# A change to a kernel

A Trainium2 kernel in raw Bass. Each change is traced through the code before it is run; then its result is given, and at the end why.

## The inputs

The reference program's inputs, by name, type and shape:

~~~text
L0_attn_a_x: float32 [8, 256, 128]
L0_attn_a_W_in: float32 [128, 512]
L0_attn_a_W_xproj: float32 [256, 96]
L0_attn_a_W_dt: float32 [64, 256]
L0_attn_a_b_dt: float32 [256]
L0_attn_a_A_log: float32 [256, 16]
L0_attn_a_D: float32 [256]
L0_attn_a_W_out: float32 [256, 128]
L0_attn_b_Wq: float32 [128, 128]
L0_attn_b_Wk: float32 [128, 128]
L0_attn_b_Wv: float32 [128, 128]
L0_attn_b_conv_q: float32 [128, 4]
L0_attn_b_conv_k: float32 [128, 4]
L0_attn_b_conv_v: float32 [128, 4]
L0_attn_b_W_init: float32 [1, 16, 8, 8]
L0_attn_b_ln_gamma: float32 [8]
L0_attn_b_ln_beta: float32 [8]
L0_attn_b_Wg: float32 [128, 128]
L0_attn_b_Wo: float32 [128, 128]
L0_ffn_router_w: float32 [8, 128]
L0_ffn_router_b: float32 [8]
L0_ffn_lang_w: float32 [4, 128]
L0_ffn_lang_b: float32 [4]
L0_ffn_w1: float32 [8, 128, 512]
L0_ffn_b1: float32 [8, 512]
L0_ffn_w2: float32 [8, 512, 128]
L0_ffn_b2: float32 [8, 128]
L1_attn_a_Wq: float32 [128, 32]
L1_attn_a_bq: float32 [32]
L1_attn_a_Wk: float32 [128, 32]
L1_attn_a_bk: float32 [32]
L1_attn_a_Wv: float32 [128, 32]
L1_attn_a_bv: float32 [32]
L1_attn_a_Wg: float32 [128, 32]
L1_attn_a_bg: float32 [32]
L1_attn_a_Wo: float32 [32, 128]
L1_attn_a_bo: float32 [128]
L1_attn_b_Wq: float32 [128, 128]
L1_attn_b_bq: float32 [128]
L1_attn_b_Wl: float32 [128, 32]
L1_attn_b_bl: float32 [32]
L1_attn_b_Wk: float32 [32, 128]
L1_attn_b_bk: float32 [128]
L1_attn_b_Wv: float32 [32, 128]
L1_attn_b_bv: float32 [128]
L1_attn_b_Wo: float32 [128, 128]
L1_attn_b_bo: float32 [128]
L1_ffn_wqkv: float32 [2, 128, 1536]
L1_ffn_q_scale: float32 [2, 64]
L1_ffn_k_scale: float32 [2, 64]
L1_ffn_wo: float32 [2, 512, 128]
L1_ffn_ln_g: float32 [2, 128]
L1_ffn_ln_b: float32 [2, 128]
L1_ffn_w1: float32 [2, 128, 682]
L1_ffn_b1: float32 [2, 682]
L1_ffn_w2: float32 [2, 341, 128]
L1_ffn_b2: float32 [2, 128]
L2_attn_a_in_proj_w: float32 [128, 512]
L2_attn_a_conv_w: float32 [256, 1, 4]
L2_attn_a_conv_b: float32 [256]
L2_attn_a_x_proj_w: float32 [256, 96]
L2_attn_a_dt_proj_w: float32 [64, 256]
L2_attn_a_dt_proj_b: float32 [256]
L2_attn_a_A_log: float32 [256, 16]
L2_attn_a_D: float32 [256]
L2_attn_a_out_proj_w: float32 [256, 128]
L2_attn_b_Wq: float32 [128, 128]
L2_attn_b_bq: float32 [128]
L2_attn_b_Wk: float32 [128, 128]
L2_attn_b_bk: float32 [128]
L2_attn_b_Wv: float32 [128, 128]
L2_attn_b_bv: float32 [128]
L2_attn_b_Wo: float32 [128, 128]
L2_attn_b_bo: float32 [128]
L2_ffn_gate_w: float32 [8, 128]
L2_ffn_w1: float32 [8, 128, 352]
L2_ffn_w2: float32 [8, 352, 128]
L2_ffn_w3: float32 [8, 128, 352]
L3_attn_a_qkv_w: float32 [384, 128]
L3_attn_a_proj_w: float32 [128, 128]
L3_attn_a_proj_b: float32 [128]
L3_attn_b_norm1_w: float32 [128]
L3_attn_b_norm2_w: float32 [128]
L3_attn_b_g_wq: float32 [128, 128]
L3_attn_b_g_kv_down: float32 [128, 32]
L3_attn_b_g_k_up: float32 [32, 32]
L3_attn_b_g_v_up: float32 [32, 32]
L3_attn_b_g_wo: float32 [128, 128]
L3_attn_b_l_wq: float32 [128, 128]
L3_attn_b_l_wk: float32 [128, 32]
L3_attn_b_l_wv: float32 [128, 32]
L3_attn_b_l_wo: float32 [128, 128]
L3_ffn_slot_init: float32 [64, 128]
L3_ffn_w1: float32 [256, 64]
L3_ffn_b1: float32 [64]
L3_ffn_w2: float32 [64, 64]
L3_ffn_b2: float32 [64]
L3_ffn_tau: float32 [1]
L3_ffn_Wih: float32 [384, 128]
L3_ffn_Whh: float32 [384, 128]
L3_ffn_bih: float32 [384]
L3_ffn_bhh: float32 [384]
L3_ffn_wq: float32 [128, 32]
L3_ffn_bq: float32 [32]
L3_ffn_wk: float32 [128, 32]
L3_ffn_bk: float32 [32]
L3_ffn_wv: float32 [128, 128]
L3_ffn_bv: float32 [128]
L3_ffn_ln_g: float32 [128]
L3_ffn_ln_b: float32 [128]
L3_ffn_wvp: float32 [128, 128]
L3_ffn_bvp: float32 [128]
L3_ffn_wo: float32 [128, 128]
L3_ffn_bo: float32 [128]
~~~

## The kernel

This version passes the check below. Parts that the changes do not touch are left out, as marked.

~~~python
from contextlib import ExitStack
import collections
import numpy as np
import concourse.bass as bass
from concourse import mybir
ALU = mybir.AluOpType
ACT = mybir.ActivationFunctionType
F32 = mybir.dt.float32
BF16 = mybir.dt.bfloat16
AX = mybir.AxisListType.X
P = 128
BATCHES, TOKENS = 8, 256
N_STREAMS = 4
PER_STREAM = BATCHES // N_STREAMS
COLS = PER_STREAM * TOKENS
TILES = COLS // P
BANK = 512
# ... lines 18 to 39 left out
def constants():
# ... lines 41 to 55 left out
    half = np.arange(0, hd, 2, dtype=f)
# ... lines 57 to 93 left out
def rotations():
    out, f, ch = {}, np.float32, np.arange(P)
    c_q, c_k, half = ch // HEADS8, ch % 32 // 4, ch % 64 // 32
# ... lines 97 to 109 left out
def by_channel(w, swap=0):
    heads = w.reshape(w.shape[0], -1, HD8)
# ... lines 112 to 130 left out
                       "w2": k_tiles(p[n + "w2"].reshape(-1, P))}
# ... lines 132 to 147 left out
            f"w1{d}": p[n + "w1"][d], f"w2{d}": k_tiles(p[n + "w2"][d]), f"b2{d}": as_cols(p[n + "b2"][d]),
# ... lines 149 to 165 left out
                       "w2": np.concatenate([k_tiles(p[n + "w2"][i]) for i in range(e)], 1)}
# ... lines 167 to 194 left out
def over(ap, shape):
    return ap.broadcast_to(shape)
# ... lines 197 to 199 left out
class Engine:
    def __init__(self, engine):
        self.engine, self.free, self.passed = engine, 0.0, {}
    def wait_ge(self, sem, value):
        if self.passed.get(sem.name, 0) < value:
            self.passed[sem.name] = value
            self.engine.wait_ge(sem, value)
    def delay(self, function):
        return 0.0
class Tensor(Engine):
    STEP, SPAN, ENOUGH = 30, 3413.3, 0.37
    def __init__(self, engine):
        super().__init__(engine)
        self.ends, self.at, self.known = [[0.0] * 4 for _ in range(4)], 0.0, 0.0
        self.span, self.used, self.clock = 0, collections.Counter(), 0.5
# ... lines 215 to 233 left out
        self.free = self.known = max(max(row) for row in self.ends)
    def matmul(self, out, lhsT, rhs, start=True, stop=True, **kw):
        n, m = cols(out), lhsT.shape[-1]
        self.spend(out, rhs, max(4 * n / 2.4, 2 * m / 1.2) + 15 if rhs.dtype == F32 else max(n / 2.4, m / 2.0) + 5)
        return self.engine.matmul(out, lhsT, rhs, start=start, stop=stop, **kw)
# ... lines 239 to 250 left out
    def activation(self, out, src, function, **kw):
        if function not in self.IN_EVERY_TABLE and self.table_of(function) != self.table:
            self.table = self.table_of(function)
            self.free += self.SWITCH
            if self.table == self.LN_EXP:
                self.engine.add_instruction(mybir.InstLoadActFuncSet(
                    name=self.nc.get_next_instruction_name(), act_func_set_id=self.LN_EXP_TABLE))
        self.free += 175 + 0.833 * cols(out) + 200 * ("accum_out" in kw)
        self.free += 90 * sum(k in kw and not isinstance(kw[k], float) for k in ("bias", "scale"))
        return self.engine.activation(out, src, function, **kw)
class Vector(Engine):
    fixed, per_col = 150, 1 / 0.96
    def spend(self, out, factor=1.0):
        self.free += self.fixed + factor * self.per_col * cols(out)
    def tensor_tensor(self, out, a, b, op):
        self.spend(out, 1.6 if cols(out) >= BANK and a.space == b.space else 1.0)
        return self.engine.tensor_tensor(out, a, b, op)
    def tensor_scalar(self, out, src, *args):
        self.spend(out)
        return self.engine.tensor_scalar(out, src, *args)
    def scalar_tensor_tensor(self, out, *args):
        self.spend(out)
        return self.engine.scalar_tensor_tensor(out, *args)
# ... lines 274 to 279 left out
    def tensor_reduce(self, out, src, axis, op, **kw):
        self.spend(src)
        return self.engine.tensor_reduce(out, src, axis, op, **kw)
    def tensor_tensor_reduce(self, out, *args):
        self.spend(out)
        return self.engine.tensor_tensor_reduce(out, *args)
# ... lines 286 to 299 left out
class Sync(Engine):
    ISSUE, FIXED, PER_BYTE = 410, 1500, 1 / 150
    def __init__(self, engine):
        super().__init__(engine)
        self.queues = 0.0
# ... lines 305 to 310 left out
class Program:
    def __init__(self, engine, steps, parent=None):
        self.engine, self.steps, self.parent = engine, steps, parent
        self.got, self.key, self.function, self.inner = None, None, None, 0
class Core:
    def __init__(self, nc, ctx):
        self.nc, self.ctx = nc, ctx
        self.engines = {"pe": Tensor(nc.tensor), "act": Scalar(nc.scalar), "dve": Vector(nc.vector),
                        "pool": Pool(nc.gpsimd), "sp": Sync(nc.sync)}
        self.engines["act"].nc = nc
        self.sems, self.count, self.value, self.now = {}, {}, {}, None
# ... lines 322 to 326 left out
    def post(self, key, by=1, later=LATENCY, name=None):
        name = name or (f"load_{key[2]}" if key[1] == "load" else f"{key[1]}_{self.now}")
        sem = self.semaphore(name)
        self.count[name] += by
        assert key not in self.value, key
        self.value[key] = sem, self.count[name], self.engines[self.now].free + later
        return sem, by
# ... lines 334 to 374 left out
class Weights:
    def __init__(self, buf, where):
        self.buf, self.where = buf, where
# ... lines 378 to 380 left out
class Stream:
    def __init__(self, core, index, x, scratch, psum, const, masks):
        self.core, self.index, self.x, self.scratch, self.psum = core, index, x, scratch, psum
        self.c, self.m = const, masks
        self.a, self.b = psum[:, 0:BANK], psum[:, BANK:2 * BANK]
class Part:
    number = 0
    def __init__(self, s, w, group, ready):
        Part.number += 1
        self.id, self.s, self.w, self.group, self.ready = Part.number, s, w, group, ready
        self.x, self.c, self.m, self.a, self.b, self.core = s.x, s.c, s.m, s.a, s.b, s.core
        self.used = 0
        self.lay_out()
    def __getitem__(self, key):
        return (self.id, *key) if isinstance(key, tuple) else (self.id, key)
    def post(self, *key):
        return self.core.post((self.id, *key))
# ... lines 398 to 401 left out
    def take(self, *shape, parts=P):
        n = int(np.prod(shape))
        ap = self.s.scratch[0:parts, self.used:self.used + n]
        self.used += n
        assert self.used <= self.s.scratch.shape[1], (self.used, shape)
        if len(shape) == 2:
            ap = ap.rearrange("p (a b) -> p a b", b=shape[1])
        if len(shape) == 3:
            ap = ap.rearrange("p (a b c) -> p a b c", b=shape[1], c=shape[2])
        return ap
    def take_bf16(self, n, parts=P):
# ... lines 413 to 415 left out
class Norm:
    def __init__(self, b, tag, ready, src, out, center, mean, eps, gain=None, shift=None):
        self.b, self.tag, self.ready, self.src, self.out = b, tag, ready, src, out
        self.center, self.mean, self.eps, self.gain, self.shift = center, mean, eps, gain, shift
        n = src.shape[-1]
        mark = b.used
        self.sq = b.take(n)
        b.used = mark
        self.one, self.two = b.a[:, 0:n], b.b[:, 0:n]
        self.centred = src if center is None else self.one
# ... lines 426 to 437 left out
        e.activation(self.sq, self.two, ACT.Ln, bias=self.eps).then_inc(*b.post("norm", "logvar", tag))
# ... lines 439 to 444 left out
            e.tensor_tensor(self.out, self.centred, self.sq, ALU.mult).then_inc(*b.post("normed", tag))
# ... lines 446 to 449 left out
                e.tensor_scalar(self.out, self.out, self.gain, None, ALU.mult).then_inc(*b.post("normed", tag))
            else:
                e.tensor_scalar(self.out, self.out, self.gain, self.shift, ALU.mult, ALU.add).then_inc(*b.post("normed", tag))
        e.wait_ge(*(yield b["normed", tag]))
def layer_norm(b, tag, ready, src, out, gain=None, shift=None):
# ... lines 455 to 466 left out
    e.tensor_copy(parts[0:32], rest[0:32]).then_inc(*b.post("parts", tag))
    e.wait_ge(*(yield b["parts", tag]))
class Scan(Part):
    D, N = 2, 16
    def __init__(self, s, w, group, ready, conv, a_is_exp, clip):
        self.conv, self.a_is_exp, self.clip = conv, a_is_exp, clip
        super().__init__(s, w, group, ready)
# ... lines 474 to 496 left out
        for bt in range(PER_STREAM):
# ... lines 498 to 536 left out
    def act(self, e):
# ... lines 538 to 543 left out
        e.activation(self.A, self.A, ACT.Copy, scale=-1.0).then_inc(*self.post("softplus", "neg_a"))
        e.wait_ge(*(yield self["softplus", "neg_a"]))
        for bt in range(PER_STREAM):
# ... lines 547 to 567 left out
            for n in range(N):
# ... lines 569 to 571 left out
                for d in range(D):
                    last = e.activation(self.decay[n % 2][:, d, 1:T], self.delta[:, d, 1:T],
                                        ACT.Exp if self.a_is_exp else ACT.Identity, scale=self.A[:, d, n:n + 1],
                                        bias=0.0 if self.a_is_exp else 1.0)
# ... lines 576 to 588 left out
        for bt in range(PER_STREAM):
# ... lines 590 to 637 left out
        for bt in range(PER_STREAM):
# ... lines 639 to 666 left out
        for name, before in (("q", ("normed", "x")), ("k", ("normed", "q")), ("v", ("normed", "k"))):
# ... lines 668 to 674 left out
        for bt in range(PER_STREAM):
# ... lines 676 to 760 left out
        e.tensor_tensor(self.x, self.x, self.b, ALU.add).then_inc(*self.post("x_out"))
# ... lines 762 to 793 left out
        last = e.max(top[:, r, :], values[:, r, :])
# ... lines 795 to 800 left out
        last = e.match_replace(kept[:, r, :], top[:, r, :], values[:, r, :], 2 * fill)
# ... lines 802 to 804 left out
class GateRows:
    def __init__(self, b, ready, gates, rows_16, rows=None):
        self.b, self.ready, self.gates, self.rows_16, self.rows = b, ready, gates, rows_16, rows
        n = self.n = gates.shape[2]
        mark = b.used
        self.part = b.take_bf16(TILES * n).rearrange("p (t n) -> p t n", n=n)
        self.rest, self.by_token = b.take(TILES, n), b.take(TILES, 3, n)
        b.used = mark
# ... lines 813 to 828 left out
        e.tensor_copy(self.part, self.gates).then_inc(*b.post("gate", "first"))
        e.wait_ge(*(yield b["gate", "first"]))
        e.tensor_tensor(self.rest, self.gates, self.part, ALU.subtract).then_inc(*b.post("gate", "rest"))
        e.wait_ge(*(yield b["gate", "rest"]))
        e.wait_ge(*(yield b["gate", "part_0"]))
        e.tensor_copy(self.part, self.rest).then_inc(*b.post("gate", "second"))
        e.wait_ge(*(yield b["gate", "second"]))
        e.tensor_copy(self.by_token[:, :, 1, :], self.part).then_inc(*b.post("gate", "part_1"))
        e.wait_ge(*(yield b["gate", "part_1"]))
        e.tensor_tensor(self.by_token[:, :, 2, :], self.rest, self.part, ALU.subtract).then_inc(*b.post("gate", "part_2"))
        if self.rows is not None:
            e.wait_ge(*(yield b["gate", "rows_16"]))
            e.tensor_copy(self.rows, b.a[0:3 * self.n, :]).then_inc(*b.post("gate", "rows"))
# ... lines 842 to 853 left out
        self.h, self.gate = self.take(COLS), self.take(COLS)
# ... lines 855 to 938 left out
        self.sizes = [min(P, self.hidden - i) for i in range(0, self.hidden, P)]
# ... lines 940 to 999 left out
        e.tensor_tensor(self.x, self.x, self.b, ALU.add).then_inc(*self.post("x_out"))
# ... lines 1001 to 1018 left out
        for c, before in (("q", None), ("k", "q"), ("g", "k")):
# ... lines 1020 to 1041 left out
        for c, f, before in (("q", ACT.Identity, None), ("k", ACT.Sigmoid, "q"), ("g", ACT.Sigmoid, "k")):
# ... lines 1043 to 1049 left out
        e.activation(self.v_all, self.a, ACT.Identity, bias=w["bv"]).then_inc(*self.post("v_all"))
# ... lines 1051 to 1076 left out
class Attention(Part):
    STACK, HALF, UNITS = 3 * 3 * HD8, HEADS8 // 2, 2 * PER_STREAM
    STEPS, TURN_LAST, VALUES, TURN_FIRST, OUT, SUMS = 8, 1, 3, 5, 2, 4
    def __init__(self, s, w, group, ready, latent, masked):
        self.latent, self.masked = latent, masked
        super().__init__(s, w, group, ready)
    def lay_out(self):
        H = self.HALF
# ... lines 1085 to 1091 left out
        q1, k1, self.freed_by = self.s.spare[self.group]
        slots = [(self.take(n), self.take(n)), (q1, k1)]
        self.q_rows, self.k_rows = ([ap[i][0:self.rows].bitcast(BF16).rearrange("p (h n) -> p h n", n=TOKENS) for ap in slots] for i in range(2))
        self.src = slots[0][0][0:self.w["Wl"].shape[-1], 0:COLS] if self.latent else self.xn
# ... lines 1096 to 1099 left out
        small = self.take(3 * TOKENS // 2)
# ... lines 1101 to 1107 left out
        self.parts = self.take_bf16(2 * 3 * COLS).rearrange("p (q i n) -> p q i n", i=3, n=COLS)
# ... lines 1109 to 1140 left out
        for bt in range(PER_STREAM):
# ... lines 1142 to 1198 left out
        bt, first = u // 2, (u % 2) * self.HALF + 4 * s
# ... lines 1200 to 1229 left out
        for bt in range(PER_STREAM):
# ... lines 1231 to 1250 left out
        for i, (n, bank) in enumerate((("q", self.a), ("k", self.b))):
# ... lines 1252 to 1300 left out
        for i, (n, bank) in enumerate((("q", self.a), ("k", self.b))):
            e.wait_ge(*(yield self["parts", 0, i]))
            e.scalar_tensor_tensor(self.rest[:, i, :], bank, w[f"b{n}"], self.parts[:, i, 0, :], ALU.add, ALU.subtract).then_inc(*self.post("parts", "rest", i))
# ... lines 1304 to 1349 left out
            e.tensor_tensor(self.parts[:, i, 2, :], self.rest[:, i, :], self.parts[:, i, 1, :], ALU.subtract).then_inc(*self.post("parts", 2, i))
# ... lines 1351 to 1369 left out
        for bt in range(PER_STREAM):
# ... lines 1371 to 1374 left out
        for bt in range(PER_STREAM):
            cols = slice(bt * TOKENS, (bt + 1) * TOKENS)
            e.dma_start(self.s.q_out[bt].rearrange("i p n -> p i n"), self.parts[:, 1, :, cols]).then_inc(*self.post_dma("written", bt))
    def sp_stack(self, e):
        e.wait_ge(*(yield self["proj", "v"]))
        for u in range(self.UNITS):
            bt, slot, heads = u // 2, u % 2, slice((u % 2) * self.HALF, (u % 2 + 1) * self.HALF)
# ... lines 1382 to 1399 left out
class BlockAttention(Attention):
    STEPS, TURN_LAST, VALUES, TURN_FIRST, OUT, SUMS = 4, 0, 1, 2, 1, 2
    def lay_out(self):
        H = self.HALF
# ... lines 1404 to 1413 left out
        self.sums, self.means = self.take(2, TILES), self.take(2, TILES)
        self.prod, self.sims = self.take(TILES, 2), self.take(2 * TILES, 2)
        self.second, self.first = self.take(2, TILES), self.take(2, TILES)
# ... lines 1417 to 1424 left out
        self.parts = self.take_bf16(2 * 3 * COLS).rearrange("p (q i n) -> p q i n", i=3, n=COLS)
# ... lines 1426 to 1447 left out
    def heads(self, i):
        return [(j, t, 2 * i + j) for j in range(2) for t in range(2)]
# ... lines 1450 to 1468 left out
        bt, first = u // 2, (u % 2) * self.HALF + 4 * s
# ... lines 1470 to 1499 left out
        last = e.tensor_reduce(self.sums[:, 0, :], v2(self.a, P), AX, ALU.add)
# ... lines 1501 to 1504 left out
        for bt in range(PER_STREAM):
# ... lines 1506 to 1509 left out
        e.tensor_tensor(self.rest[:, 0, :], self.a, self.parts[:, 0, 0, :], ALU.subtract).then_inc(*self.post("parts", "rest", 0))
# ... lines 1511 to 1516 left out
        for i, bank in enumerate((self.b, self.a)):
# ... lines 1518 to 1532 left out
                e.tensor_tensor(self.rest[:, 1, :], keys, self.parts[:, 1, 0, :], ALU.subtract).then_inc(*self.post("parts", "rest", 1))
# ... lines 1534 to 1549 left out
class Gqa(Part):
# ... lines 1551 to 1628 left out
    def pe_scores(self, e, kind, n, step):
        bt, g = self.groups[n]
        first, heads, c, wide = self.steps(kind)[step]
# ... lines 1632 to 1635 left out
        e.matmul(self.a[:, 0:heads * wide].rearrange("p (h n) -> p h n", n=wide), self.k_rows[bt][:, c, g, :],
                 self.q_rows[bt][:, 4 * g + first:4 * g + first + heads, P * c:P * c + wide]).then_inc(*self.post("scores", kind, n, step))
# ... lines 1638 to 1677 left out
    def act(self, e):
# ... lines 1679 to 1681 left out
        for kind in ("global", "local"):
            yield from self.norms[kind].act(e)
            if kind == "global":
                e.wait_ge(*(yield self["proj", "latent"]))
                e.activation(self.latent, self.b[0:m, :], ACT.Copy).then_inc(*self.post("latent"))
            e.wait_ge(*(yield self["rope", kind, "cos"]))
            e.wait_ge(*(yield self["v_ones"]))
            e.activation(self.v[:, :, :, 0:HD8], self.b[:, P:2 * P].rearrange("p (t g c) -> p t g c", g=self.KV, c=HD8),
                         ACT.Copy).then_inc(*self.post("token", "v_tok", kind))
            e.wait_ge(*(yield self["rope", kind, "rotated"]))
            e.activation(self.tmp, self.qk, ACT.Square).then_inc(*self.post("rope", kind, "squares"))
            e.wait_ge(*(yield self["rope", kind, "means"], ACT.Ln))
            e.activation(self.tmp, self.both, ACT.Ln, bias=self.c["eps"][:, 2:3]).then_inc(*self.post("rope", kind, "logs"))
            e.wait_ge(*(yield self["rope", kind, "logs"], ACT.Exp))
            e.activation(self.tmp, self.tmp, ACT.Exp, scale=-0.5).then_inc(*self.post("rope", kind, "rstd"))
            e.wait_ge(*(yield self["rope", kind, "normed"]))
            e.activation(self.parts[:, 0, :], self.qk, ACT.Copy).then_inc(*self.post("parts", kind, 0))
            e.wait_ge(*(yield self["parts", kind, "rest"]))
            e.activation(self.parts[:, 1, :], self.tmp, ACT.Copy).then_inc(*self.post("parts", kind, 1))
# ... lines 1701 to 1704 left out
    def act_exps(self, e, kind):
        for n in range(len(self.groups)):
            for step, (_, heads, _, wide) in enumerate(self.steps(kind)):
# ... lines 1708 to 1710 left out
                e.activation(self.pt[step][:, 0:heads * wide], self.a[:, 0:heads * wide], ACT.Exp, scale=HD8 ** -0.5).then_inc(*self.post("exp", kind, n, step))
    def act_sums(self, e, kind):
        for n, (bt, g) in enumerate(self.groups):
# ... lines 1714 to 1716 left out
            e.activation(self.o_sums, self.b[:, 0:TOKENS], ACT.Copy).then_inc(*self.post("o_sums", kind, n))
            if g == self.KV - 1:
                e.wait_ge(*(yield self["turn", "o_back", kind, bt]))
                e.activation(self.xn[:, bt * TOKENS:(bt + 1) * TOKENS], self.half_b, ACT.Copy).then_inc(*self.post("o", kind, bt))
    def dve(self, e):
# ... lines 1722 to 1727 left out
        for kind in ("global", "local"):
            yield from self.norms[kind].dve(e)
            cos_q, sin_q = (over(w[f"{f}_q_{kind}"].unsqueeze(1), [P, PER_STREAM, TOKENS]) for f in ("cos", "sin"))
            e.wait_ge(*(yield self["proj", kind]))
            e.tensor_tensor(q_cos, cos_q, q_in, ALU.mult)
            e.tensor_tensor(k_cos, w[f"cos_k_{kind}"], k_in, ALU.mult).then_inc(*self.post("rope", kind, "cos"))
            e.wait_ge(*(yield self["proj", kind, "swapped"]))
            e.tensor_tensor(q_sin, sin_q, q_in, ALU.mult)
            e.tensor_tensor(k_sin, w[f"sin_k_{kind}"], k_in, ALU.mult).then_inc(*self.post("rope", kind, "sin"))
            e.wait_ge(*(yield self["rope", kind, "sin"]))
            e.tensor_tensor(self.qk, self.qk, self.tmp, ALU.add).then_inc(*self.post("rope", kind, "rotated"))
            e.wait_ge(*(yield self["rope", kind, "rstd"]))
            e.tensor_tensor(self.qk, self.qk, self.tmp, ALU.mult).then_inc(*self.post("rope", kind, "normed"))
            e.wait_ge(*(yield self["rope", kind, "normed"]))
            e.wait_ge(*(yield self["parts", kind, 0]))
            e.tensor_tensor(self.tmp, self.qk, self.parts[:, 0, :], ALU.subtract).then_inc(*self.post("parts", kind, "rest"))
            e.wait_ge(*(yield self["parts", kind, "rest"]))
            e.wait_ge(*(yield self["parts", kind, 1]))
            e.tensor_tensor(self.parts[:, 2, :], self.tmp, self.parts[:, 1, :], ALU.subtract).then_inc(*self.post("parts", kind, 2))
# ... lines 1747 to 1750 left out
        e.tensor_tensor(self.x, self.x, self.y, ALU.add).then_inc(*self.post("x_out"))
    def mask(self, e, kind, n, step):
        _, heads, _, wide = self.steps(kind)[step]
        here = min(wide, self.width(kind)[1])
        p = self.pt[step][:, 0:heads * wide].rearrange("p (h n) -> p h n", n=wide)[:, :, 0:here]
        mask = self.m["causal" if kind == "global" else "band32"][:, 0:here]
        return e.tensor_tensor(p, p, over(mask.unsqueeze(1), [P, heads, here]), ALU.mult).then_inc(*self.post("masked", kind, n, step))
# ... lines 1758 to 1762 left out
    def dve_divide(self, e, kind):
        turned = self.half_b.rearrange("p (q j c) -> p q j c", q=2, j=4)
        for n, (bt, g) in enumerate(self.groups):
# ... lines 1766 to 1768 left out
            e.reciprocal(self.inverse, turned[:, :, :, HD8]).then_inc(*self.post("sums", kind, n))
            e.wait_ge(*(yield self["sums", kind, n]))
            here = self.o_tok[:, :, 32 * g:32 * g + 32].rearrange("p q (j c) -> p q j c", c=HD8)
            e.tensor_tensor(here, turned[:, :, :, 0:HD8], over(self.inverse.unsqueeze(3), [P, 2, 4, HD8]), ALU.mult).then_inc(*self.post("o_tok", kind, n))
# ... lines 1773 to 1777 left out
    def sp(self, e):
        for kind in ("global", "local"):
            e.wait_ge(*(yield self["parts", kind, 2]))
            for bt in range(PER_STREAM):
                q_out, k_stack = self.s.q_out[bt], self.s.k_stack[bt]
                e.dma_start(q_out.rearrange("i p n -> p i n"), self.parts[:, :, bt * TOKENS:(bt + 1) * TOKENS]).then_inc(*self.post_dma("stack", bt, kind, "q"))
                for half in range(2):
                    rows = self.k_block(bt, half)[0]
                    for i in range(3):
                        key = "written" if (half, i) == (1, 2) else ("k", half, i)
                        e.dma_start(k_stack[:, i, :, half].rearrange("j p n -> p j n"), self.parts[rows, :, COLS:]).then_inc(*self.post_dma("stack", bt, kind, key))
            for bt in range(PER_STREAM):
                e.wait_ge(*(yield self["stack", bt, kind, "written"]))
            for bt in range(PER_STREAM):
                for before in self.freed_by if bt else ():
                    for j in range(N_STREAMS):
                        e.wait_ge(*(yield self.core.parts[j][before]["x_out"]))
# ... lines 1795 to 1802 left out
def xpos_tables(tables, d):
    T2, HD = TOKENS // P, 64
    n = T2 * HD
    at = [v2(tables[:, (4 * d + i) * n:(4 * d + i + 1) * n], HD) for i in range(4)]
    return {"q": at[0], "k": at[1]}, {"q": at[2], "k": at[3]}
def prepare_xpos(e, core, c, w, tables):
    T2, HD = TOKENS // P, 64
    half = HD // 2
    e.wait_ge(*(yield (0, "load", "constants")))
    e.wait_ge(*(yield (0, "load", "L1_local")))
    for d in range(2):
        cos_t, sin_t = xpos_tables(tables, d)
        for n in "qk":
            g = w[f"{n}_scale{d}"]
            e.tensor_tensor(cos_t[n], v2(c[f"xpos_cos_{n}"], HD), over(g.unsqueeze(1), [P, T2, HD]), ALU.mult)
            for i in range(2):
                o, p = slice(half * i, half * i + half), slice(half - half * i, 2 * half - half * i)
                last = e.tensor_tensor(sin_t[n][:, :, o], v2(c[f"xpos_sin_{n}"], HD)[:, :, o],
# ... lines 1821 to 1829 stand in the diff
        e.wait_ge(*(yield self.free))
        e.matmul(self.bank, self.h, self.w_cols).then_inc(*b.post("proj", self.tag))
        e.wait_ge(*(yield b["rope", "rotated", self.tag]))
        for i in range(4):
            last = e.transpose(self.bank[:, i * P:(i + 1) * P], self.tok[:, i * P:(i + 1) * P], b.c["ident"])
        last.then_inc(*b.post("turn", "turned", self.tag))
# ... lines 1836 to 1871 stand in the diff
        self.nk, self.mask, self.chunks = nk, b.m[f"band64_{t}"], self.CHUNKS[t]
        self.at = list(reversed(range(len(self.chunks))))
        width = len(self.chunks) * P
        banks = b.a, b.b
        self.S = [v2(bank[:, 0:2 * nk], nk) for bank in banks]
        self.turned = [v2(bank[:, 0:2 * width], width) for bank in banks]
        half = v2(buf, BANK)
        self.p = half[:, :, 0:2 * nk].rearrange("p i (j k) -> p i j k", k=nk)
        self.pt = half[:, :, 0:2 * width].rearrange("p i (j k) -> p i j k", k=width)
        self.pv = b.a[:, 0:2 * P]
    def pe_scores(self, e):
        b, tag, HD = self.b, self.tag, 64
        for key in self.ready:
            e.wait_ge(*(yield key))
        for j in range(2):
            for i in range(2):
                rows = slice(i * HD, (i + 1) * HD)
# ... lines 1889 to 1891 left out
    def pe_values(self, e, after):
        b, tag, HD = self.b, self.tag, 64
# ... lines 1894 to 1903 left out
        for j in range(2):
            for c, (vc, size) in enumerate(self.chunks):
                for i in range(2):
                    head = 4 * self.u + 2 * j + i
                    last = e.matmul(self.pv[i * HD:(i + 1) * HD, j * P:(j + 1) * P], self.v[0:size, vc, head * HD:(head + 1) * HD],
# ... lines 1909 to 1911 left out
    def act_exp(self, e):
        b, tag = self.b, self.tag
        for j in range(2):
            e.wait_ge(*(yield b["maxima", "masked", tag, j], ACT.Exp))
            for i in range(2):
                p = self.p[:, i, j, :]
                last = e.activation(p, p, ACT.Exp, bias=self.m[:, 2 * j + i:2 * j + i + 1], scale=-1.0, accum_out=self.sums[:, 2 * j + i:2 * j + i + 1])
            last.then_inc(*b.post("exp", tag, j))
    def act_values(self, e):
        b, tag = self.b, self.tag
        e.wait_ge(*(yield b["turn", "p_turned", tag]))
        e.activation(self.pt[:, 0], self.turned[0], ACT.Copy).then_inc(*b.post("pt", tag, 0))
        e.wait_ge(*(yield b["pv", tag]))
# ... lines 1925 to 1934 stand in the diff
        b, tag = self.b, self.tag
        for j in range(2):
            e.wait_ge(*(yield b["exp", tag, j]))
            sums = self.sums[:, 2 * j:2 * j + 2]
            e.reciprocal(sums, sums).then_inc(*b.post("sums", "inverse", tag, j))
    def dve_values(self, e):
        b, tag = self.b, self.tag
        e.wait_ge(*(yield b["turn", "p_turned", tag]))
        e.tensor_copy(self.pt[:, 1], self.turned[1]).then_inc(*b.post("pt", tag, 1))
    def pool(self, e):
        b, tag = self.b, self.tag
        for j in range(2):
            e.wait_ge(*(yield b["sums", "inverse", tag, j]))
            p = self.p[:, :, j, :]
            e.tensor_tensor(p, p, over(self.sums[:, 2 * j:2 * j + 2].unsqueeze(2), [P, 2, self.nk]), ALU.mult).then_inc(*b.post("p", tag, j))
    def done(self):
        return self.b["o", self.tag]
class LocalLayer:
    def __init__(self, b, d, ready, y):
        H, HD, T2 = 8, 64, TOKENS // P
        self.b, self.d, self.ready, self.y = b, d, ready, y
        self.inner = inner = H * HD
        w = self.w = b.w
        mark = b.used
        self.h = b.take(COLS)
        after = b.used
        self.q, self.k, self.v = b.take(inner // P, TOKENS), b.take(inner // P, TOKENS), b.take(3, inner)
        tok, buf = b.take(inner), b.take(2 * BANK)
        small = [(b.take(4), b.take(4)) for _ in range(2)]
# ... lines 1964 to 1970 stand in the diff
        for bt in range(PER_STREAM):
            start = b["shifted", d] if bt == 0 else b["added", d, bt - 1, T2 - 1]
            for t in range(T2):
                first = bt * TOKENS + t * P
                h = self.h[:, first:first + P]
                for kind, done, before, at in (("k", self.keys, start, inner), ("q", self.queries, b["k", d, bt, t], 0)):
                    done[bt, t] = Rotated(b, self.banks[t], (d, kind, bt, t), b["shifted", d], before, h, w[f"wqkv{d}"][:, at:at + inner],
                                          cos_t[kind][:, t:t + 1, :], sin_t[kind][:, t:t + 1, :], *works[t], ss[t])
                for u in range(2):
                    n = 2 * t + u
# ... lines 1981 to 1992 stand in the diff
        return [(c, first, min(P, TOKENS - first)) for c, first in enumerate(self.FIRST_TOKEN) if (c > 0) == i]
    def value_key(self, bt, c):
        return ("value", "values", self.d, bt) if c == 2 else ("value", self.d, bt, c)
    def done(self):
        return self.b["layer_out", self.d]
    def pe(self, e):
        b, d, w, inner, T2 = self.b, self.d, self.w, self.inner, TOKENS // P
        for bt in range(PER_STREAM):
            yield [self.pe_bank(e, bt, 0), self.pe_bank(e, bt, 1)]
            units = [self.units[bt, n] for n in range(2 * T2)]
            yield from units[0].pe_scores(e)
            for n, unit in enumerate(units):
                after = units[n + 1] if n + 1 < len(units) else None
                if after is not None:
                    yield from after.pe_scores(e)
                if after is None:
                    e.wait_ge(*(yield units[n - 1].done()))
                yield from unit.pe_values(e, after)
                if unit.u:
                    e.wait_ge(*(yield unit.done()))
                    for i in range(inner // P):
                        last = e.matmul(b.b[:, 0:P], w[f"wo{d}"][:, i * P:(i + 1) * P], self.o[:, i, :], start=(i == 0), stop=(i == inner // P - 1))
# ... lines 2015 to 2028 stand in the diff
        yield from self.queries[bt, t].pe(e)
        before = b["q", d, bt, t]
        for c, first, n in self.value_chunks(t):
            t0 = bt * TOKENS + first
            e.wait_ge(*(yield before))
            e.matmul(bank[0:n, :], self.h[:, t0:t0 + n], self.w[f"wqkv{d}"][:, 2 * self.inner:3 * self.inner]).then_inc(*b.post("proj", "proj_v", d, bt, c))
            before = b[self.value_key(bt, c)]
    def act(self, e):
        b, d, w, T2 = self.b, self.d, self.w, TOKENS // P
        for bt in range(PER_STREAM):
            yield [self.act_bank(e, bt, 0), self.act_bank(e, bt, 1)]
            units = [self.units[bt, n] for n in range(2 * T2)]
            yield [self.act_exps(e, units), self.act_values(e, units)]
# ... lines 2042 to 2050 stand in the diff
    def act_values(self, e, units):
        for unit in units:
            yield from unit.act_values(e)
    def act_bank(self, e, bt, t):
        b, d, bank = self.b, self.d, self.banks[t]
        yield from self.keys[bt, t].act(e)
        e.wait_ge(*(yield b["turn", "turned", (d, "k", bt, t)]))
        e.activation(self.k[:, :, t * P:(t + 1) * P], v2(bank, P), ACT.Copy).then_inc(*b.post("k", d, bt, t))
        yield from self.queries[bt, t].act(e)
        for c, first, n in self.value_chunks(t):
            if c < 2:
                e.wait_ge(*(yield b["proj", "proj_v", d, bt, c]))
                e.activation(self.v[0:n, c, :], bank[0:n, :], ACT.Copy).then_inc(*b.post(*self.value_key(bt, c)))
    def dve(self, e):
        b, d, w, T2 = self.b, self.d, self.w, TOKENS // P
        y, h, half = v2(self.y, TOKENS), v2(self.h, TOKENS), P // 2
        e.wait_ge(*(yield self.ready))
        e.tensor_copy(h[0:half], y[0:half])
        e.memset(h[half:P, :, 0:1], 0.0)
        e.tensor_copy(h[half:P, :, 1:TOKENS], y[half:P, :, 0:TOKENS - 1]).then_inc(*b.post("shifted", d))
        e.wait_ge(*(yield (0, "xpos")))
        for bt in range(PER_STREAM):
            yield [self.dve_bank(e, bt, 0), self.dve_bank(e, bt, 1)]
            units = [self.units[bt, n] for n in range(2 * T2)]
            yield [self.dve_scores(e, units), self.dve_inverses(e, units), self.dve_values(e, bt, units)]
        e.wait_ge(*(yield b["added", d, PER_STREAM - 1, T2 - 1]))
        e.tensor_copy(h[0:half], y[0:half])
        e.memset(h[half:P, :, 0:1], 0.0)
        e.tensor_copy(h[half:P, :, 1:TOKENS], y[half:P, :, 0:TOKENS - 1]).then_inc(*b.post("shifted", "shifted_2", d))
        yield from self.norm.dve(e)
# ... lines 2081 to 2089 stand in the diff
    def dve_inverses(self, e, units):
        for unit in units:
            yield from unit.dve_inverse(e)
    def dve_values(self, e, bt, units):
        b, d = self.b, self.d
        for unit in units:
            yield from unit.dve_values(e)
            if unit.u:
                e.wait_ge(*(yield b["out", d, bt, unit.t]))
                first = bt * TOKENS + unit.t * P
                ys = self.y[:, first:first + P]
                e.tensor_tensor(ys, ys, b.b[:, 0:P], ALU.add).then_inc(*b.post("added", d, bt, unit.t))
    def dve_bank(self, e, bt, t):
        b, d, bank = self.b, self.d, self.banks[t]
# ... lines 2104 to 2106 left out
        e.tensor_copy(self.q[:, :, t * P:(t + 1) * P], v2(bank, P)).then_inc(*b.post("q", d, bt, t))
        for c, first, n in self.value_chunks(t):
            if c == 2:
                e.wait_ge(*(yield b["proj", "proj_v", d, bt, c]))
                e.tensor_copy(self.v[0:n, c, :], bank[0:n, :]).then_inc(*b.post(*self.value_key(bt, c)))
    def pool(self, e):
        for bt in range(PER_STREAM):
            yield [self.pool_bank(e, bt, 0), self.pool_bank(e, bt, 1)]
            for n in range(4):
                yield from self.units[bt, n].pool(e)
# ... lines 2117 to 2119 left out
class Local(Part):
    def lay_out(self):
        self.y = self.take(COLS)
        self.second, self.freed_by = self.s.spare[self.group]
        self.norm = layer_norm(self, "x", self.ready, self.x, self.y)
        self.layers = [LocalLayer(self, 0, self["normed", "x"], self.y)]
        self.layers.append(LocalLayer(self, 1, self.layers[0].done(), self.y))
    def pe(self, e):
        e.wait_ge(*(yield self.loaded()))
        yield from self.norm.pe(e)
        for layer in self.layers:
            yield from layer.pe(e)
# ... lines 2132 to 2137 stand in the diff
        e.wait_ge(*(yield self.loaded()))
        yield from self.norm.dve(e)
        for before in self.freed_by:
            for stream in self.core.parts:
                e.wait_ge(*(yield stream[before]["x_out"]))
        for layer in self.layers:
            yield from layer.dve(e)
        e.wait_ge(*(yield self.layers[1].done()))
        e.tensor_tensor(self.x, self.x, self.y, ALU.add).then_inc(*self.post("x_out"))
# ... lines 2147 to 2150 left out
class Slots(Part):
    N, TOP = 64, 8
    def lay_out(self):
        N, w = self.N, self.w
        B = PER_STREAM
        M = self.M = B * N
# ... lines 2157 to 2168 left out
    def pe(self, e):
# ... lines 2170 to 2173 left out
        e.wait_ge(*(yield self["normed", "x"]))
# ... lines 2175 to 2191 left out
        last.then_inc(*self.post("slot", "sums"))
# ... lines 2193 to 2197 left out
        last.then_inc(*self.post("gate", "inputs"))
# ... lines 2199 to 2218 left out
        e.wait_ge(*(yield self["normed", "slots"]))
# ... lines 2220 to 2233 left out
    def act(self, e):
# ... lines 2235 to 2238 left out
        e.wait_ge(*(yield self["slot", "hidden"], ACT.Gelu))
        e.activation(self.hT, self.a[0:N, :], ACT.Gelu, bias=self.col[0:N, 1:2]).then_inc(*self.post("slot", "hT"))
        e.wait_ge(*(yield self["slot", "x_turned"]))
        e.activation(self.x_tok, v2(self.a, P), ACT.Copy).then_inc(*self.post("slot", "x_tok"))
# ... lines 2243 to 2247 left out
        e.activation(self.new, self.tmp, ACT.Tanh).then_inc(*self.post("slot", "tanh"))
        e.wait_ge(*(yield self["slot", "qkv"]))
        e.activation(self.qk[:, 0, :], self.a[0:DQ, 0:M], ACT.Identity, bias=w["bq"])
        e.activation(self.qk[:, 1, :], self.a[0:DQ, M:2 * M], ACT.Identity, bias=w["bk"]).then_inc(*self.post("slot", "qk"))
        S = v2(self.a[0:N, 0:M], N)
# ... lines 2253 to 2257 left out
        e.activation(self.prT, v2(self.b[0:N, 0:M], N), ACT.Copy).then_inc(*self.post("slot", "pt"))
        yield from self.norm2.act(e)
        e.wait_ge(*(yield self["slot", "alpha_turned"]))
        e.activation(self.hT, self.b[0:N, :], ACT.Copy).then_inc(*self.post("slot", "alpha_t"))
        e.wait_ge(*(yield self["slot", "read"]))
        e.activation(self.xn, self.a, ACT.Copy).then_inc(*self.post("slot", "read_out"))
    def dve(self, e):
        w, N, M, B, TOP, col = self.w, self.N, self.M, PER_STREAM, self.TOP, self.col
        logits, alpha, si, gi, gh, new, tmp = self.logits, self.alpha, self.si, self.gi, self.gh, self.new, self.tmp
# ... lines 2267 to 2278 left out
        e.tensor_tensor(logits, over(w["b2"].unsqueeze(1), [P, TILES, N]), v2(self.b[:, 0:TILES * N], N), ALU.add).then_inc(*self.post("slot", "raw_logits"))
# ... lines 2280 to 2288 left out
        e.wait_ge(*(yield self["slot", "sums"]))
# ... lines 2290 to 2294 left out
        e.wait_ge(*(yield self["gate", "inputs"]))
# ... lines 2296 to 2298 left out
        last.then_inc(*self.post("gate", "parts"))
        e.wait_ge(*(yield self["gate", "parts"]))
# ... lines 2301 to 2304 left out
        e.tensor_tensor(v2(tmp, N), v2(gi[:, 0, :], N), over(gh[:, 2:3, :], [P, B, N]), ALU.mult).then_inc(*self.post("slot", "reset"))
        e.wait_ge(*(yield self["slot", "reset"]))
        e.tensor_tensor(tmp, tmp, gi[:, 2, :], ALU.add).then_inc(*self.post("slot", "candidate"))
        e.wait_ge(*(yield self["slot", "tanh"]))
        e.tensor_tensor(v2(tmp, N), over(w["slots"].unsqueeze(1), [P, B, N]), v2(new, N), ALU.subtract).then_inc(*self.post("slot", "difference"))
        e.wait_ge(*(yield self["slot", "difference"]))
        e.tensor_tensor(tmp, tmp, gi[:, 1, :], ALU.mult).then_inc(*self.post("slot", "held"))
        e.wait_ge(*(yield self["slot", "held"]))
        e.tensor_tensor(new, new, tmp, ALU.add).then_inc(*self.post("slot", "new"))
        e.wait_ge(*(yield self["slot", "qkv"]))
        e.tensor_tensor(self.vt, over(w["bv"][0:N].unsqueeze(1), [N, B, P]), v2(self.b[0:N, 0:B * P], P), ALU.add).then_inc(*self.post("slot", "v"))
        m, pr = self.rowN, self.pr
        e.wait_ge(*(yield self["slot", "scores"]))
        e.tensor_reduce(m, v2(self.a[0:N, 0:M], N), AX, ALU.max).then_inc(*self.post("slot", "max"))
# ... lines 2319 to 2321 left out
        e.tensor_reduce(m, pr, AX, ALU.add).then_inc(*self.post("slot", "sum_p"))
# ... lines 2323 to 2325 left out
        e.tensor_tensor(pr, pr, over(m.unsqueeze(2), [N, B, N]), ALU.mult).then_inc(*self.post("slot", "p"))
# ... lines 2327 to 2357 left out
def build(nc, x_dram, out_dram, packed_dram, where):
    with ExitStack() as ctx:
        core = Core(nc, ctx)
# ... lines 2361 to 2375 left out
        scratch = ctx.enter_context(nc.sbuf_tensor("scratch", [P, N_STREAMS * SCRATCH], F32))
        psum = ctx.enter_context(nc.psum_tensor("psum", [P, N_STREAMS * 2 * BANK], F32))
# ... lines 2378 to 2464 left out
~~~

## The check

Each version is built for the chip and then run in the instruction-level simulator with its race detector on. The run must end, and the outputs must be finite and agree with the reference within bounds. A version can fail by a data race, a semaphore race, a deadlock, NaN or inf, wrong values, a read of memory that it has not written, or a refusal by the build. The simulator fills memory that was never written with NaN and refuses most reads of bytes that still belong to an earlier tile.

## Change 1, to the kernel above

~~~diff
--- before.py
+++ after.py
@@ -1821,9 +1821,10 @@
                                        over(g[:, p].unsqueeze(1), [P, T2, half]), ALU.mult)
     last.then_inc(*core.post((0, "xpos")))
 class Rotated:
-    def __init__(self, b, bank, tag, ready, free, h, w_cols, cos_t, sin_t, tmp, tok, ss):
+    def __init__(self, b, bank, tag, ready, free, h, w_cols, cos_t, sin_t, tmp, tok, squares, ss):
         self.b, self.bank, self.tag, self.ready, self.free, self.h, self.w_cols = b, bank, tag, ready, free, h, w_cols
-        self.cos_t, self.sin_t, self.tmp, self.tok, self.ss = cos_t, sin_t, tmp, tok, ss
+        self.cos_t, self.sin_t, self.tmp, self.tok, self.squares, self.ss = cos_t, sin_t, tmp, tok, squares, ss
+        self.is_k = tag[1] == "k"
     def pe(self, e):
         b = self.b
         e.wait_ge(*(yield self.ready))
@@ -1836,36 +1837,49 @@
     def act(self, e):
         b = self.b
         e.wait_ge(*(yield b["proj", self.tag]))
-        e.activation(self.tmp, self.bank, ACT.Square).then_inc(*b.post("squares", self.tag))
+        e.activation(self.squares, self.bank, ACT.Square).then_inc(*b.post("squares", self.tag))
+        if not self.is_k:
+            e.activation(self.tmp, self.bank, ACT.Copy).then_inc(*b.post("rope", "in_sbuf", self.tag))
         e.wait_ge(*(yield b["rope", "sum_squares", self.tag], ACT.Ln))
         e.activation(self.ss, self.ss, ACT.Ln, scale=2.0 ** 24).then_inc(*b.post("rope", "log_squares", self.tag))
         e.wait_ge(*(yield b["rope", "log_squares", self.tag], ACT.Exp))
         e.activation(self.ss, self.ss, ACT.Exp, scale=-0.5, bias=b.c["eps"][:, 3:4]).then_inc(*b.post("rope", "inverse_norm", self.tag))
     def dve(self, e):
         b, H, HD = self.b, 8, 64
-        half = HD // 2
         heads = lambda ap: v2(ap, HD)
-        e.wait_ge(*(yield b["squares", self.tag]))
-        e.tensor_reduce(self.ss, heads(self.tmp), AX, ALU.add).then_inc(*b.post("rope", "raw_squares", self.tag))
-        e.wait_ge(*(yield b["rope", "raw_squares", self.tag]))
-        e.tensor_scalar(self.ss, self.ss, 1e-24, None, ALU.max).then_inc(*b.post("rope", "sum_squares", self.tag))
-        e.wait_ge(*(yield b["rope", "inverse_norm", self.tag]))
-        e.tensor_tensor(heads(self.tmp), heads(self.bank), over(self.ss.unsqueeze(2), [P, H, HD]), ALU.mult).then_inc(*b.post("rope", "unit", self.tag))
-        e.wait_ge(*(yield b["rope", "unit", self.tag]))
-        for i in range(2):
-            o, pa = slice(half * i, half * i + half), slice(half - half * i, 2 * half - half * i)
-            last = e.tensor_tensor(heads(self.tok)[:, :, o], heads(self.tmp)[:, :, pa], over(self.sin_t[:, :, o], [P, H, half]), ALU.mult)
-        last.then_inc(*b.post("rope", "sines", self.tag))
+        if self.is_k:
+            e.wait_ge(*(yield b["squares", self.tag]))
+            e.tensor_reduce(self.ss, heads(self.squares), AX, ALU.add).then_inc(*b.post("rope", "raw_squares", self.tag))
+            e.wait_ge(*(yield b["rope", "raw_squares", self.tag]))
+            e.tensor_scalar(self.ss, self.ss, 1e-24, None, ALU.max).then_inc(*b.post("rope", "sum_squares", self.tag))
+            e.wait_ge(*(yield b["rope", "inverse_norm", self.tag]))
+            e.tensor_tensor(heads(self.tmp), heads(self.bank), over(self.ss.unsqueeze(2), [P, H, HD]), ALU.mult).then_inc(*b.post("rope", "unit", self.tag))
+            e.wait_ge(*(yield b["rope", "unit", self.tag]))
+            self.dve_sines(e, self.tmp)
+        else:
+            e.wait_ge(*(yield b["proj", self.tag]))
+            self.dve_sines(e, self.bank)
+            e.wait_ge(*(yield b["squares", self.tag]))
+            e.tensor_reduce(self.ss, heads(self.squares), AX, ALU.add).then_inc(*b.post("rope", "sum_squares", self.tag))
+            e.wait_ge(*(yield b["rope", "inverse_norm", self.tag]))
+            e.tensor_scalar(self.ss, self.ss, -8.0, -8.0e12, ALU.mult, ALU.max).then_inc(*b.post("rope", "factor", self.tag))
+    def dve_sines(self, e, src):
+        halves = lambda ap: ap.rearrange("p (h i c) -> p h i c", i=2, c=32)
+        sines = over(self.sin_t.rearrange("p o (i c) -> p o i c", c=32), [P, 8, 2, 32])
+        e.tensor_tensor(halves(self.tok), halves(src)[:, :, ::-1, :], sines, ALU.mult).then_inc(*self.b.post("rope", "sines", self.tag))
     def pool(self, e):
         b, H, HD = self.b, 8, 64
         heads = lambda ap: v2(ap, HD)
+        if not self.is_k:
+            e.wait_ge(*(yield b["rope", "in_sbuf", self.tag]))
         e.wait_ge(*(yield b["rope", "sines", self.tag]))
         e.tensor_tensor(heads(self.tmp), heads(self.tmp), over(self.cos_t, [P, H, HD]), ALU.mult).then_inc(*b.post("rope", "cosines", self.tag))
         e.wait_ge(*(yield b["rope", "cosines", self.tag]))
         e.tensor_tensor(self.tok, self.tok, self.tmp, ALU.add).then_inc(*b.post("rope", "rotated", self.tag))
 class LocalUnit:
     CHUNKS = {0: [(0, P)], 1: [(1, P), (2, 64)]}
-    def __init__(self, b, tag, ready, t, u, buf, m, sums, q, k, v, o):
+    def __init__(self, b, tag, ready, t, u, buf, m, sums, factor, q, k, v, o):
+        self.factor, self.factor_ready = factor, b["rope", "factor", (tag[0], "q", tag[1], t)]
         self.b, self.tag, self.ready, self.t, self.u, self.m, self.sums = b, tag, ready, t, u, m, sums
         self.q, self.k, self.v, self.o = q, k, v, o
         self.lo, nk = 64 * t, P + 64 * t
@@ -1925,10 +1939,12 @@
         e.activation(self.o[:, 2 * self.u:2 * self.u + 2, :], v2(self.pv, P), ACT.Copy).then_inc(*b.post("o", tag))
     def dve_masked(self, e):
         b, tag = self.b, self.tag
+        e.wait_ge(*(yield self.factor_ready))
         e.wait_ge(*(yield b["scores", tag]))
         for j in range(2):
             for i in range(2):
-                last = e.tensor_tensor_reduce(self.p[:, i, j, :], self.S[i][:, j, :], self.mask, -8.0, 1.0e38, ALU.add, ALU.min,
+                h = 4 * self.u + 2 * j + i
+                last = e.tensor_tensor_reduce(self.p[:, i, j, :], self.S[i][:, j, :], self.mask, self.factor[:, h:h + 1], 1.0e38, ALU.add, ALU.min,
                                               self.m[:, 2 * j + i:2 * j + i + 1])
             last.then_inc(*b.post("maxima", "masked", tag, j))
     def dve_inverse(self, e):
@@ -1964,7 +1980,7 @@
         bufs = buf, b.second
         ss = [b.take(H), b.take(H)]
         self.o = v2(tok, P)
-        works = [(buf[:, 0:inner], tok), (self.v[:, 1, :], self.v[:, 2, :])]
+        works = [(buf[:, 0:inner], tok, buf[:, inner:2 * inner]), (self.v[:, 1, :], self.v[:, 2, :], b.second[:, 0:inner])]
         cos_t, sin_t = xpos_tables(b.s.xpos, d)
         self.banks = b.a, b.b
         self.keys, self.queries, self.units = {}, {}, {}
@@ -1981,12 +1997,12 @@
                     free = [b["maxima", "masked", (d, bt, *divmod(n - 1, 2)), 1]] if n else [b["value", d, bt, 0], b["value", "values", d, bt]]
                     if n >= 2:
                         free.append(b["o", (d, bt, *divmod(n - 2, 2))] if n % 2 == 0 else b["added", d, bt, t - 1])
-                    self.units[bt, n] = LocalUnit(b, (d, bt, t, u), free, t, u, bufs[n % 2], *small[n % 2], self.q, self.k, self.v, self.o)
+                    self.units[bt, n] = LocalUnit(b, (d, bt, t, u), free, t, u, bufs[n % 2], *small[n % 2], ss[t], self.q, self.k, self.v, self.o)
         b.used = after
         hid = w[f"w1{d}"].shape[-1] // 2
         self.hid, self.sizes = hid, [min(P, hid - i) for i in range(0, hid, P)]
         self.norm = layer_norm(b, ("ff", d), b["shifted", "shifted_2", d], self.h, self.h, w[f"ln_g{d}"], w[f"ln_b{d}"])
-        self.gate = b.take(COLS)
+        self.gate = b.take(len(self.sizes), COLS)
         b.used = mark
     FIRST_TOKEN = (0, 64, 192)
     def value_chunks(self, i):
@@ -2015,14 +2031,22 @@
                     last.then_inc(*b.post("out", d, bt, unit.t))
         yield from self.norm.pe(e)
         n = len(self.sizes)
+        e.wait_ge(*(yield b["normed", ("ff", d)]))
         for i, m in enumerate(self.sizes):
-            ca, cg = i * P, self.hid + i * P
-            e.wait_ge(*(yield b["glu", d, i - 1] if i else b["normed", ("ff", d)]))
-            e.matmul(b.a[0:m, :], w[f"w1{d}"][:, cg:cg + m], self.h).then_inc(*b.post("up", d, i))
-            e.wait_ge(*(yield b["gelu", d, i]))
-            e.matmul(b.a[0:m, :], w[f"w1{d}"][:, ca:ca + m], self.h).then_inc(*b.post("side", d, i))
+            c = self.hid + i * P
+            if i >= 2:
+                e.wait_ge(*(yield b["gelu", d, i - 2]))
+            e.matmul(self.bank(i)[0:m, :], w[f"w1{d}"][:, c:c + m], self.h).then_inc(*b.post("up", d, i))
+        for i, m in enumerate(self.sizes):
+            e.wait_ge(*(yield b["glu", d, i - 2] if i >= 2 else b["gelu", d, n - 2 + i]))
+            e.matmul(self.bank(n + i)[0:m, :], w[f"w1{d}"][:, i * P:i * P + m], self.h).then_inc(*b.post("side", d, i))
+        e.wait_ge(*(yield b["glu", d, n - 2]))
+        for i, m in enumerate(self.sizes):
             e.wait_ge(*(yield b["glu", d, i]))
-            e.matmul(b.b, w[f"w2{d}"][0:m, i * P:(i + 1) * P], self.gate[0:m, :], start=(i == 0), stop=(i == n - 1)).then_inc(*b.post("down", d, i))
+            last = e.matmul(self.bank(2 * n), w[f"w2{d}"][0:m, i * P:(i + 1) * P], self.gate[0:m, i, :], start=(i == 0), stop=(i == n - 1))
+        last.then_inc(*b.post("down", d))
+    def bank(self, i):
+        return self.banks[i % 2]
     def pe_bank(self, e, bt, t):
         b, d, bank = self.b, self.d, self.banks[t]
         yield from self.keys[bt, t].pe(e)
@@ -2042,9 +2066,7 @@
         yield from self.norm.act(e)
         for i, m in enumerate(self.sizes):
             e.wait_ge(*(yield b["up", d, i], ACT.Gelu))
-            if i:
-                e.wait_ge(*(yield b["down", d, i - 1]))
-            e.activation(self.gate[0:m, :], b.a[0:m, :], ACT.Gelu, bias=w[f"b1g{d}"][0:m, i:i + 1]).then_inc(*b.post("gelu", d, i))
+            e.activation(self.gate[0:m, i, :], self.bank(i)[0:m, :], ACT.Gelu, bias=w[f"b1g{d}"][0:m, i:i + 1]).then_inc(*b.post("gelu", d, i))
     def act_exps(self, e, units):
         for unit in units:
             yield from unit.act_exp(e)
@@ -2081,9 +2103,10 @@
         for i, m in enumerate(self.sizes):
             e.wait_ge(*(yield b["gelu", d, i]))
             e.wait_ge(*(yield b["side", d, i]))
-            e.scalar_tensor_tensor(self.gate[0:m, :], b.a[0:m, :], w[f"b1a{d}"][0:m, i:i + 1], self.gate[0:m, :], ALU.add, ALU.mult).then_inc(*b.post("glu", d, i))
-        e.wait_ge(*(yield b["down", d, len(self.sizes) - 1]))
-        e.scalar_tensor_tensor(self.y, b.b, w[f"b2{d}"], self.y, ALU.add, ALU.add).then_inc(*b.post("layer_out", d))
+            gate = self.gate[0:m, i, :]
+            e.scalar_tensor_tensor(gate, self.bank(len(self.sizes) + i)[0:m, :], w[f"b1a{d}"][0:m, i:i + 1], gate, ALU.add, ALU.mult).then_inc(*b.post("glu", d, i))
+        e.wait_ge(*(yield b["down", d]))
+        e.scalar_tensor_tensor(self.y, self.bank(2 * len(self.sizes)), w[f"b2{d}"], self.y, ALU.add, ALU.add).then_inc(*b.post("layer_out", d))
     def dve_scores(self, e, units):
         for unit in units:
             yield from unit.dve_masked(e)
@@ -2132,6 +2155,9 @@
     def act(self, e):
         e.wait_ge(*(yield self.loaded()))
         yield from self.norm.act(e)
+        for before in self.freed_by:
+            for stream in self.core.parts:
+                e.wait_ge(*(yield stream[before]["x_out"]))
         for layer in self.layers:
             yield from layer.act(e)
     def dve(self, e):
~~~

### Trace

**Step 1. The hunks in order.**
1. `Rotated.__init__` gains a `squares` buffer and `is_k`.
2. `act` writes Square into `squares`. For q it adds a Copy of `self.bank` into `tmp` (post `in_sbuf`). `dve` splits into two paths. The q path waits only on `proj`, calls `dve_sines(e, self.bank)`, reduces without the 1e-24 clamp, and turns `ss` into `factor`. `dve_sines` is one instruction with `[:, :, ::-1, :]`. `pool` waits on `in_sbuf` for q.
3. `LocalUnit` takes `factor` and `factor_ready`.
4. `dve_masked` replaces the scale -8.0 by the pointer `factor[:, h:h + 1]`.
5. `works` gains squares buffers: `buf[:, inner:2 * inner]` for t=0 and `b.second[:, 0:inner]` for t=1.
6. The units get `ss[t]`, and `gate` becomes `[P, n, COLS]`.
7. The feed-forward `pe` runs all up matmuls, then all side, then all down, alternating banks through `bank(i)`. There is one `down` post.
8. Gelu reads `bank(i)` and writes `gate[:, i, :]`. The wait on `down` is removed.
9. The glu step reads `bank(n + i)`, and the output step reads `bank(2n)`.
10. `Local.act` waits on `x_out` of the `freed_by` parts.

**Step 2. The q projection bank.** Take d=0, bt=0, t=0, with tag `(0, "q", 0, 0)` and bank `b.a`. `inner` = 512 fp32 values, so the projection fills the whole 2 KiB bank on all 128 partitions:

`e.matmul(self.bank, self.h, self.w_cols).then_inc(*b.post("proj", self.tag))`

ScalarE then runs:
- `e.wait_ge(*(yield b["proj", self.tag]))`
- `e.activation(self.squares, self.bank, ACT.Square)`
- `e.activation(self.tmp, self.bank, ACT.Copy)`

VectorE, on the q path, runs:
- `e.wait_ge(*(yield b["proj", self.tag]))`
- `self.dve_sines(e, self.bank)`

Is the VectorE read of the bank ordered against the two ScalarE reads? The VectorE wait on `squares` stands after `dve_sines`. No VectorE line waits on `in_sbuf`, and no ScalarE line waits on `sines`.

The VectorE lines of `dve_bank` around this (2104 to 2106) are left out. An earlier wait there likely concerns the k stage.

Before the change, the VectorE read of the bank came after `inverse_norm`, which ScalarE posts after its Square, so the two engines never met. Now both are released by the same increment. The Trainium skill, page "PSUM — Partial Sum Buffer", states that two different engines on one bank and quadrant at once collide. It counts a ScalarE read against a VectorE read among such pairs, and it reports wrong data for the readers. The same pair recurs for t=1 in `b.b`, for bt=1, and for d=1. This is an unordered bank conflict in the first q stage of every stream.

**Step 3. The transposes back into that bank.** The TensorE transposes wait on `rotated`. Pool posts `rotated` after waiting on `in_sbuf`, `sines` and `cosines`. `in_sbuf` is posted by the Copy, which follows the Square on ScalarE's in-order queue and increments the same counter. All three reads therefore precede the overwrite.

**Step 4. The squares buffers.** `buf` holds 1024 columns, so `buf[:, 512:1024]` fits and is disjoint from `tmp` in `buf[:, 0:512]`.
- The k reduce of `squares` comes before `rotated`, then the k copy, then the q `proj`, so the q Square follows it.
- The q reduce of `squares` is overwritten next by `dve_masked` on VectorE, which waits on `factor_ready`. That post follows the reduce through `inverse_norm`.
- Unit n=1 writes `b.second` and waits only on the factor of t=0, while the t=1 reduce reads `b.second[:, 0:512]`. The `yield [self.dve_bank(e, bt, 0), self.dve_bank(e, bt, 1)]` issues both banks first. The t=1 `tensor_scalar` waits on `inverse_norm` before any `dve_masked` issues, which orders the pair.
- For bt=1, the k Square follows `proj`, which follows `b["added", d, 0, 1]`, so the earlier units are done with both buffers.
- The first ScalarE write into `b.second` is covered by the waits of hunk 10.

**Step 5. `ss` as factor.** `ss[t]` is written by the `tensor_scalar` that posts `factor` and read by `dve_masked` after `factor_ready`. The tag `(tag[0], "q", tag[1], t)` equals `(d, "q", bt, t)`. For u=1, j=1, i=1, h = 4+2+1 = 7, inside 8 columns. The rewrite of `ss[t]` by the k reduce of the next batch comes after `added`.

For values, rotation is linear, so dividing the scores by the norm of q per token and head equals normalising q first. The partitions of the scores are the query tokens of tile t, which are the partitions of `ss[t]`. The mask is added before scaling and is now multiplied by 8/|q| instead of 8. Its fill value is in left-out lines.

The clamp is gone for q, so a zero sum would give Ln(0) = -inf, then Exp = +inf, then -inf after the multiply, which `max` limits to -8e12. An infinity appears on the way for an all-zero q head. Token 0 has only half its channels zeroed by the shift, so that is not expected.

**Step 6. Operand legality.** On the q path `dve_sines` has one PSUM tensor input and one SBUF input, in a four-dimensional pattern with step -32 on a middle dimension. The partition stays in dimension 0. `sin_t` is `[P, 1, 64]`, rearranged to `[P, 1, 2, 32]` and broadcast to `[P, 8, 2, 32]`. Output half 0 takes source half 1, as `pa` did before. The Trainium skill does not say whether `tensor_tensor_reduce` takes a pointer as its scale, or how the builder treats a negative slice, so a refusal remains possible.

**Step 7. The feed-forward banks.** n is not printed, so take n=3.
- Up 0 goes to a, up 1 to b, and up 2 to a after `gelu 0`.
- Side 0 goes to `bank(3)` = b after `gelu 1`, side 1 to `bank(4)` = a after `gelu 2`, and side 2 to `bank(5)` = b after `glu 0`, which read b.
- Down goes to `bank(6)` = a after `glu 1`, the last reader of a. `glu 2` reads b meanwhile.
- For n=2, side 0 goes to a after `gelu 0` and side 1 to b after `gelu 1`. Down goes to a after `glu 0`.

The accumulation group runs with no other matmul of this stream in that bank. Up 1 in `b.b` follows `normed`, after the norm's last bank read. Each gate slice has its own columns, which makes the removed `down` wait unnecessary. The single increment on the last matmul is sound, because the Trainium skill, page "TensorE: Matmul & The Clock Gate", states that matmuls complete in program order.

**Step 8. Space and cycles.** The gate takes n × 512 columns from `after`. The attention stage already uses 1024+1024+1536+512+1024 = 5120 columns there, so n up to 10 fits. `gate[:, 0]` overlaps the norm's `sq` as before, and Gelu follows `up`, which follows `normed`. The chain proj, squares, sum_squares, inverse_norm, factor has no backward wait. The new `x_out` waits name earlier parts that VectorE already waited on, so no cycle forms.

**Step 9. Weighing.** The buffers, the factor and the feed-forward reordering all close on quoted waits. The ScalarE and VectorE reads of the q bank in step 2 have no ordering on any schedule, and they are met in the first q stage. A build refusal of the pointer scale or the reversed slice would come earlier, but no printed line supports it. The expected first failure is a PSUM bank conflict reported as a data race.

Verdict before the run: it fails with a data race (chance of passing: 14 in 100).

### Result

The version failed with a data race.

~~~text
PsumBankConflict: PSUM bank conflict (core 0): Activation READ(psum) and the earlier DVE READ(psum) both use PSUM bank 0, partitions 0-31, and nothing orders them: the earlier instruction is DVE instruction #1003 and engine Activation is only synchronized with DVE instructions through #1001.
Prior Instruction I-7624 : DVE TensorTensor wait:S[proj_pe]>=23 out=[dt.float32@scratch_set+4608:[[25600, 128], [1, 512]]] in=[dt.float32@psum_set+32:[[4096, 128], [64, 8], [-32, 2], [1, 32]], dt.float32@xpos_set+256:[[1024, 128], [0, 8], [1, 64]]] op=AluOpType.mult  update:S[rope_dve]++1
Current Instruction I-7621 : ACT Activation wait:S[proj_pe]>=23 out=[dt.float32@scratch_set+5632:[[25600, 128], [1, 512]]] in=[dt.float32@psum_set:[[4096, 128], [1, 512]], 0, 1, 0] func=ActivationFunctionType.Square  update:S[squares_act]++1
~~~

## Trying a fix

Step 2 found this. The current ScalarE `Square` (I-7621) and prior VectorE sines multiply #1003 (I-7624) both wait only for `proj_pe` >= 23 and read PSUM bank 0. ScalarE's VectorE knowledge ends at #1001. Both ScalarE reads, including the `Copy`, must precede the sines.

~~~diff
--- before.py
+++ after.py
@@ -1858,7 +1858,7 @@
             self.dve_sines(e, self.tmp)
         else:
-            e.wait_ge(*(yield b["proj", self.tag]))
+            e.wait_ge(*(yield b["squares", self.tag]))
+            e.wait_ge(*(yield b["rope", "in_sbuf", self.tag]))
             self.dve_sines(e, self.bank)
-            e.wait_ge(*(yield b["squares", self.tag]))
             e.tensor_reduce(self.ss, heads(self.squares), AX, ALU.add).then_inc(*b.post("rope", "sum_squares", self.tag))
             e.wait_ge(*(yield b["rope", "inverse_norm", self.tag]))
~~~

VectorE now starts the sines after `squares` and `in_sbuf`, which are posted on separate counters, so both ScalarE reads precede it for every tag. ScalarE needs only `proj` for them, so no cycle forms, and Pool's `rotated` now carries all three reads to the transposes. The remaining risk is a hidden fault in left-out lines or in the values, such as the mask scaled by `factor`. Chance of passing: 83 in 100.

The patched version passed the check.

The run confirms that waiting for both ScalarE reads clears the conflict, with the rest of the change in place; no chip ran the patched version. The patch cures the fault and gives up only the sines' start straight after `proj`, beside ScalarE's reads, which the bank rule forbids. "must precede the sines" is too strict: it is enough that a wait orders the reads, in either direction, and ScalarE could wait for the sines instead. "both ScalarE reads precede it for every tag" holds for q tags only: the k path posts no `in_sbuf`, and its sines read `self.tmp`.

## Why change 1 failed

By the PSUM page named in step 2, two engines must not access one bank and quadrant at once, reads included. Before the change VectorE read the bank only after `inverse_norm`, which follows the Square through `squares` and `sum_squares`.

A chip could be harmed too (not run): one increment releases both readers, and that page reports status 1004 and mostly wrong data for overlapping readers.

The trace in hindsight. Step 2 decided it, naming the pair that the message reports.

Step 3 is false in "increments the same counter". `post` names a semaphore from `key[1]` and the engine, so the Square increments `squares_act`, as the message shows, and the Copy increments `rope_act`. The Square's order before the transposes rested there on ScalarE queue order alone. In the patched version the VectorE wait on `squares` before the sines supplies it.

The doubts of step 6 are settled: the step `[-32, 2]` was built, and the patched version keeps the pointer scale and passed.

Left-out lines underlie step 2 (the earlier waits of `dve_bank`), step 4 (how a yielded list is issued), step 5 (the mask's fill value) and step 7 (n, and the norm's last bank read).

To carry over. When a change moves a VectorE read of a PSUM bank earlier, so that it waits only on the matmul, list every access by another engine to the same quadrants of that bank that could still be in flight, and find a chain of waits, in either direction, that orders it against the read. Two reads need that wait as much as a write does.
